# Repacking the pairwise-interaction rows into twelve couples and three loose features, with full 32-row quadrants and three layer-1 chunks

A Trainium2 kernel in raw Bass, reviewed for correctness before it was run.

## The reference

~~~python
import numpy as np
import jax
import jax.numpy as jnp
def _softmax(x, axis=-1):
    return jax.nn.softmax(x, axis=axis)
def _gelu(x):
    return jax.nn.gelu(x, approximate=True)
def _silu(x):
    return jax.nn.silu(x)
def _sigmoid(x):
    return jax.nn.sigmoid(x)
def _layernorm(x, axis=-1, eps=1e-05):
    m = jnp.mean(x, axis=axis, keepdims=True)
    v = jnp.var(x, axis=axis, keepdims=True)
    return (x - m) / jnp.sqrt(v + eps)
def _scatter_add(tgt, idx, src, axis=0):
    return tgt.at[idx].add(src)
def _segment_sum(src, seg, n):
    return jax.ops.segment_sum(src, seg, n)
kernel_name = 'mk_dlrm_tower_d1_rec_r8_a03df4'
def setup_inputs(seed: int=0):
    np.random.seed(seed)
    _w = jnp.asarray
    def _rec_inputs():
        import jax
        import jax.numpy as jnp
        _tk = jax.random.key(seed)
        ids = jnp.stack([jax.random.randint(jax.random.fold_in(_tk, 200 + f), (512,), 0, v, jnp.int32) for f, v in enumerate([125000, 1000, 12500, 12500, 1250, 12500, 1250, 1000, 1000, 1000, 1000, 1000, 12500, 1000, 1000, 1000, 1250, 12500, 1000, 1250, 1250, 1250, 12500, 12500, 12500, 1000])], axis=1)
        tbl_0 = 0.05 * jax.random.normal(jax.random.fold_in(_tk, 500 + 0), (125000, 128), jnp.float32)
        tbl_1 = 0.05 * jax.random.normal(jax.random.fold_in(_tk, 500 + 1), (1000, 128), jnp.float32)
        tbl_2 = 0.05 * jax.random.normal(jax.random.fold_in(_tk, 500 + 2), (12500, 128), jnp.float32)
        tbl_3 = 0.05 * jax.random.normal(jax.random.fold_in(_tk, 500 + 3), (12500, 128), jnp.float32)
        tbl_4 = 0.05 * jax.random.normal(jax.random.fold_in(_tk, 500 + 4), (1250, 128), jnp.float32)
        tbl_5 = 0.05 * jax.random.normal(jax.random.fold_in(_tk, 500 + 5), (12500, 128), jnp.float32)
        tbl_6 = 0.05 * jax.random.normal(jax.random.fold_in(_tk, 500 + 6), (1250, 128), jnp.float32)
        tbl_7 = 0.05 * jax.random.normal(jax.random.fold_in(_tk, 500 + 7), (1000, 128), jnp.float32)
        tbl_8 = 0.05 * jax.random.normal(jax.random.fold_in(_tk, 500 + 8), (1000, 128), jnp.float32)
        tbl_9 = 0.05 * jax.random.normal(jax.random.fold_in(_tk, 500 + 9), (1000, 128), jnp.float32)
        tbl_10 = 0.05 * jax.random.normal(jax.random.fold_in(_tk, 500 + 10), (1000, 128), jnp.float32)
        tbl_11 = 0.05 * jax.random.normal(jax.random.fold_in(_tk, 500 + 11), (1000, 128), jnp.float32)
        tbl_12 = 0.05 * jax.random.normal(jax.random.fold_in(_tk, 500 + 12), (12500, 128), jnp.float32)
        tbl_13 = 0.05 * jax.random.normal(jax.random.fold_in(_tk, 500 + 13), (1000, 128), jnp.float32)
        tbl_14 = 0.05 * jax.random.normal(jax.random.fold_in(_tk, 500 + 14), (1000, 128), jnp.float32)
        tbl_15 = 0.05 * jax.random.normal(jax.random.fold_in(_tk, 500 + 15), (1000, 128), jnp.float32)
        tbl_16 = 0.05 * jax.random.normal(jax.random.fold_in(_tk, 500 + 16), (1250, 128), jnp.float32)
        tbl_17 = 0.05 * jax.random.normal(jax.random.fold_in(_tk, 500 + 17), (12500, 128), jnp.float32)
        tbl_18 = 0.05 * jax.random.normal(jax.random.fold_in(_tk, 500 + 18), (1000, 128), jnp.float32)
        tbl_19 = 0.05 * jax.random.normal(jax.random.fold_in(_tk, 500 + 19), (1250, 128), jnp.float32)
        tbl_20 = 0.05 * jax.random.normal(jax.random.fold_in(_tk, 500 + 20), (1250, 128), jnp.float32)
        tbl_21 = 0.05 * jax.random.normal(jax.random.fold_in(_tk, 500 + 21), (1250, 128), jnp.float32)
        tbl_22 = 0.05 * jax.random.normal(jax.random.fold_in(_tk, 500 + 22), (12500, 128), jnp.float32)
        tbl_23 = 0.05 * jax.random.normal(jax.random.fold_in(_tk, 500 + 23), (12500, 128), jnp.float32)
        tbl_24 = 0.05 * jax.random.normal(jax.random.fold_in(_tk, 500 + 24), (12500, 128), jnp.float32)
        tbl_25 = 0.05 * jax.random.normal(jax.random.fold_in(_tk, 500 + 25), (1000, 128), jnp.float32)
        _rk = jax.random.fold_in(_tk, 7)
        r_dense_features = -0.000520686 + 1.00062 * jax.random.normal(jax.random.fold_in(_rk, 101), (512, 128), jnp.float32)
        W_top1 = 0.0405887 * jax.random.normal(jax.random.fold_in(_tk, 801), (607, 512), jnp.float32)
        W_top2 = 0.0441942 * jax.random.normal(jax.random.fold_in(_tk, 802), (512, 256), jnp.float32)
        W_top3 = 0.0625 * jax.random.normal(jax.random.fold_in(_tk, 803), (256, 1), jnp.float32)
        b_top1 = jnp.zeros((512,), jnp.float32)
        b_top2 = jnp.zeros((256,), jnp.float32)
        return (r_dense_features, ids, tbl_0, tbl_1, tbl_2, tbl_3, tbl_4, tbl_5, tbl_6, tbl_7, tbl_8, tbl_9, tbl_10, tbl_11, tbl_12, tbl_13, tbl_14, tbl_15, tbl_16, tbl_17, tbl_18, tbl_19, tbl_20, tbl_21, tbl_22, tbl_23, tbl_24, tbl_25, W_top1, b_top1, W_top2, b_top2, W_top3)
    r_dense_features, ids, tbl_0, tbl_1, tbl_2, tbl_3, tbl_4, tbl_5, tbl_6, tbl_7, tbl_8, tbl_9, tbl_10, tbl_11, tbl_12, tbl_13, tbl_14, tbl_15, tbl_16, tbl_17, tbl_18, tbl_19, tbl_20, tbl_21, tbl_22, tbl_23, tbl_24, tbl_25, W_top1, b_top1, W_top2, b_top2, W_top3 = _rec_inputs()
    def _L0_rec_setup():
        import jax, jax.numpy as jnp
        import numpy as np
        F = 26
        N = F + 1
        _TRIU_I, _TRIU_J = np.triu_indices(N, k=1)
        key = jax.random.key(seed)
        k1, k2 = jax.random.split(key)
        B, D = (2048, 128)
        dense_features = jax.random.normal(k1, (B, D), dtype=jnp.float32)
        sparse_features = jax.random.normal(k2, (B, F, D), dtype=jnp.float32)
        return {'dense_features': dense_features, 'sparse_features': sparse_features}
    _L0_rec_all = _L0_rec_setup()
    _L0_rec_in = {k: v for k, v in _L0_rec_all.items() if k in ()}
    del _L0_rec_all
    return {'r_dense_features': r_dense_features, 'ids': ids, 'tbl_0': tbl_0, 'tbl_1': tbl_1, 'tbl_2': tbl_2, 'tbl_3': tbl_3, 'tbl_4': tbl_4, 'tbl_5': tbl_5, 'tbl_6': tbl_6, 'tbl_7': tbl_7, 'tbl_8': tbl_8, 'tbl_9': tbl_9, 'tbl_10': tbl_10, 'tbl_11': tbl_11, 'tbl_12': tbl_12, 'tbl_13': tbl_13, 'tbl_14': tbl_14, 'tbl_15': tbl_15, 'tbl_16': tbl_16, 'tbl_17': tbl_17, 'tbl_18': tbl_18, 'tbl_19': tbl_19, 'tbl_20': tbl_20, 'tbl_21': tbl_21, 'tbl_22': tbl_22, 'tbl_23': tbl_23, 'tbl_24': tbl_24, 'tbl_25': tbl_25, 'W_top1': W_top1, 'b_top1': b_top1, 'W_top2': W_top2, 'b_top2': b_top2, 'W_top3': W_top3}
def reference(r_dense_features, ids, tbl_0, tbl_1, tbl_2, tbl_3, tbl_4, tbl_5, tbl_6, tbl_7, tbl_8, tbl_9, tbl_10, tbl_11, tbl_12, tbl_13, tbl_14, tbl_15, tbl_16, tbl_17, tbl_18, tbl_19, tbl_20, tbl_21, tbl_22, tbl_23, tbl_24, tbl_25, W_top1, b_top1, W_top2, b_top2, W_top3):
    import jax
    import jax.numpy as jnp
    def _L0_rec_ref(dense_features, sparse_features):
        import jax, jax.numpy as jnp
        import numpy as np
        F = 26
        N = F + 1
        _TRIU_I, _TRIU_J = np.triu_indices(N, k=1)
        combined = jnp.concatenate([dense_features[:, None, :], sparse_features], axis=1)
        interactions = jnp.einsum('bnd,bmd->bnm', combined, combined)
        interactions_flat = interactions[:, _TRIU_I, _TRIU_J]
        return jnp.concatenate([dense_features, interactions_flat], axis=1)
    e = jnp.stack([tbl_0[ids[:, 0]], tbl_1[ids[:, 1]], tbl_2[ids[:, 2]], tbl_3[ids[:, 3]], tbl_4[ids[:, 4]], tbl_5[ids[:, 5]], tbl_6[ids[:, 6]], tbl_7[ids[:, 7]], tbl_8[ids[:, 8]], tbl_9[ids[:, 9]], tbl_10[ids[:, 10]], tbl_11[ids[:, 11]], tbl_12[ids[:, 12]], tbl_13[ids[:, 13]], tbl_14[ids[:, 14]], tbl_15[ids[:, 15]], tbl_16[ids[:, 16]], tbl_17[ids[:, 17]], tbl_18[ids[:, 18]], tbl_19[ids[:, 19]], tbl_20[ids[:, 20]], tbl_21[ids[:, 21]], tbl_22[ids[:, 22]], tbl_23[ids[:, 23]], tbl_24[ids[:, 24]], tbl_25[ids[:, 25]]], axis=1)
    z = _L0_rec_ref(r_dense_features, e)
    z = z.reshape(z.shape[0], -1)
    h = jnp.concatenate([z, r_dense_features], axis=1)
    h = jnp.maximum(h @ W_top1 + b_top1, 0.0)
    h = jnp.maximum(h @ W_top2 + b_top2, 0.0)
    y = h @ W_top3
    return y
_drawn_inputs = setup_inputs
def setup_inputs(seed=0):
    import zlib
    import numpy as np
    out = dict(_drawn_inputs(seed))
    spreads = {'b_top1': (0.0, 0.1), 'b_top2': (0.0, 0.1)}
    factors = {}
    for name, (base, spread) in spreads.items():
        noise = np.random.default_rng([zlib.crc32(name.encode()), seed]).standard_normal(out[name].shape)
        drawn = base * np.exp(spread * noise) if base else spread * noise
        out[name] = jnp.asarray(drawn.astype(out[name].dtype))
    for name, factor in factors.items():
        out[name] = (out[name] * factor).astype(out[name].dtype)
    return out
~~~

## The kernel before

This version passed the check below.

~~~python
from contextlib import ExitStack
import concourse.bass as bass
from concourse import mybir
ALU = mybir.AluOpType
ACT = mybir.ActivationFunctionType
F32 = mybir.dt.float32
F32R = mybir.dt.float32r
I32 = mybir.dt.int32
P = 128
QUAD = 32
TABLES = 26
FEATURES = TABLES + 1
H1, H2 = 512, 256
M1, M2 = H1 // P, H2 // P
ONEHOT = [1, 7, 8, 9, 10, 11, 13, 14]
GATHERED = [f for f in range(TABLES) if f not in ONEHOT]
SLOTS = [0] + [f + 1 for f in GATHERED] + [f + 1 for f in ONEHOT] + [0]
DENSE_AGAIN = FEATURES
FIRST_ONEHOT = 1 + len(GATHERED)
PER_GROUP = 4
GROUPS = -(-len(GATHERED) // PER_GROUP)
RING = 8
TBL_P = 125
TBL_RING = 3
VEC_RING = 8
ACT_EVERY = 5
ACT_RING = 4
LENGTH = {"dense": 9, "onehot": 35, "group": 4, "gram": 17, "l1": 11, "l2": 9, "l3": 4}
GATHER, START, LANDING = 10.4, 72, 50
WARM_UP = 14
COUPLES = TABLES // 2
CHUNKS = -(-COUPLES // 4)
BLOCK = 4
GRAM_ROWS = (BLOCK - 1) * QUAD + FEATURES + 1
PART = 8
PARTS = P // (PART * BLOCK)
def pair_row(a, b):
    i, j = min(a, b), max(a, b)
    return P + i * FEATURES - i * (i + 1) // 2 + j - i - 1
def takes_second(slot, u):
    if slot == 0 or slot == DENSE_AGAIN:
        return slot == DENSE_AGAIN
    v, second = divmod(slot - 1, 2)
    return bool(second) if v > u else not second
def pe_order(tiles):
    order, clock = [], START
    groups = [("group", t, g) for t in range(tiles) for g in range(GROUPS)]
    landing = {(t, g): LANDING + GATHER * (t * len(GATHERED) + min((g + 1) * PER_GROUP, len(GATHERED)))
               for _, t, g in groups}
    def run(step):
        nonlocal clock
        order.append(step)
        clock += LENGTH[step[0]]
        while groups and landing[groups[0][1:]] <= clock:
            order.append(groups.pop(0))
            clock += LENGTH["group"]
    for h in range(len(ONEHOT)):
        run(("onehot", h, 0))
        if h == 0:
            run(("dense", 0, 0))
    layers = []
    for t in range(tiles):
        while layers and landing[t, GROUPS - 1] > clock:
            run(layers.pop(0))
        while groups and groups[0][1] <= t:
            clock = max(clock, landing[groups[0][1:]])
            run(groups.pop(0))
        for k in range(PARTS):
            run(("gram", t, k))
            while layers and (k == PARTS - 1 or layers[0][0] == "l3" or
                              layers[0][0] == "l1" and layers[0][2] < (1, 3, 4)[k]):
                run(layers.pop(0))
        last_l3 = [("l3", t - 1, 0)] if t else []
        layers = last_l3 + [("l1", t, m) for m in range(M1)] + [("l2", t, m) for m in range(M2)]
    layers[0:2] = layers[1::-1]
    for step in layers + [("l3", tiles - 1, 0)]:
        run(step)
    return order
def dlrm_tower_kernel(nc, dense, ids, ids_rows, tables, w_pairs, w_dense, w_top2, columns, second, out):
    B = dense.shape[0]
    TILES = B // P
    NH = len(ONEHOT)
    DEPTH = tables[ONEHOT[0]].shape[0] // TBL_P
    order = pe_order(TILES)
    units = [s for s in order if s[0] in ("dense", "group", "l3")]
    unit_of = {s: n for n, s in enumerate(units)}
    act_tiles = [n for n in range(NH * DEPTH) if n % ACT_EVERY == ACT_EVERY - 1]
    vec_tiles = [n for n in range(NH * DEPTH) if n % ACT_EVERY != ACT_EVERY - 1]
    def group_tables(g):
        return range(g * PER_GROUP, min((g + 1) * PER_GROUP, len(GATHERED)))
    ctx = ExitStack()
    with ctx:
        def sb(name, shape, dt=F32):
            return ctx.enter_context(nc.sbuf_tensor(name, shape, dt))
        def pb(name, shape, dt=F32):
            return ctx.enter_context(nc.psum_tensor(name, shape, dt))
        def sem(name):
            return ctx.enter_context(nc.semaphore(name))
        feat = sb("feat", [P, B, QUAD])
        dense_rows = sb("dense_rows", [P, TILES, P])
        dense_t = sb("dense_t", [P, B])
        rows = sb("rows", [P, RING, PER_GROUP, P])
        ids_sb = sb("ids_sb", [P, TILES, TABLES], I32)
        ident = sb("ident", [P, P])
        ids_all = sb("ids_all", [P, NH, B], I32)
        row_no_i = sb("row_no_i", [P, DEPTH], I32)
        row_no = sb("row_no", [P, DEPTH])
        minus_row_no = sb("minus_row_no", [P, DEPTH])
        tbl = sb("tbl", [P, TBL_RING, DEPTH, P])
        tbl_hi = sb("tbl_hi", [P, TBL_RING, DEPTH, P], F32R)
        tbl_lo = sb("tbl_lo", [P, TBL_RING, DEPTH, P], F32R)
        vec_onehot = sb("vec_onehot", [P, VEC_RING, B], F32R)
        act_onehot = sb("act_onehot", [P, ACT_RING, B], F32R)
        distance = sb("distance", [P, 2, B])
        w1 = sb("w1", [P, CHUNKS, H1])
        wd2 = sb("wd2", [P, 2, H1])
        wd = wd2[:, 0, :]
        y = wd2[0:1, 1, :]
        w2 = sb("w2", [P, M1, H2])
        columns_sb = sb("columns_sb", [P, M2 + M1 + M2])
        w3, b1, b2 = columns_sb[:, 0:M2], columns_sb[:, M2:M2 + M1], columns_sb[:, M2 + M1:]
        second_sb = sb("second_sb", [P, CHUNKS, PART], I32)
        pairs = sb("pairs", [P, 2, CHUNKS, P])
        h1 = sb("h1", [P, M1, P])
        h2 = sb("h2", [P, M2, P])
        unit_ps = [pb(f"unit_ps{i}", [P, B]) for i in range(2)]
        gram_ps = [pb(f"gram_ps{i}", [P, PART, P]) for i in range(2)]
        mlp_ps = [pb(f"mlp_ps{i}", [P, 4, P]) for i in range(2)]
        rows_landed = [sem(f"rows_landed{r}") for r in range(RING)]
        ids_landed = sem("ids_landed")
        ids_all_landed = [sem(f"ids_all_landed{h}") for h in range(NH)]
        dense_landed = sem("dense_landed")
        tbl_landed = [sem(f"tbl_landed{r}") for r in range(TBL_RING)]
        w1_landed = sem("w1_landed")
        wd_landed = sem("wd_landed")
        w2_landed = sem("w2_landed")
        columns_landed = sem("columns_landed")
        second_landed = sem("second_landed")
        ident_zeroed = sem("ident_zeroed")
        ident_ready = sem("ident_ready")
        iota_ready = sem("iota_ready")
        row_no_ready = sem("row_no_ready")
        pads_zeroed = sem("pads_zeroed")
        pairs_zeroed = sem("pairs_zeroed")
        wd_ready = sem("wd_ready")
        unit_ready = sem("unit_ready")
        unit_stored = sem("unit_stored")
        product_ready = sem("product_ready")
        product_stored = sem("product_stored")
        tbl_hi_ready = sem("tbl_hi_ready")
        tbl_lo_ready = sem("tbl_lo_ready")
        vec_onehot_ready = sem("vec_onehot_ready")
        vec_onehot_used = sem("vec_onehot_used")
        distance_ready = sem("distance_ready")
        act_onehot_ready = sem("act_onehot_ready")
        act_onehot_used = sem("act_onehot_used")
        gram_ready = sem("gram_ready")
        first_stored = sem("first_stored")
        second_stored = sem("second_stored")
        l1_ready = sem("l1_ready")
        h1_stored = sem("h1_stored")
        l2_ready = sem("l2_ready")
        h2_stored = sem("h2_stored")
        out_written = sem("out_written")
        block = ctx.enter_context(nc.Block())
        def halves(h):
            return [slice(0, DEPTH // 2), slice(DEPTH // 2, DEPTH)] if h == 0 else [slice(0, DEPTH)]
        def released(tiles, i, used):
            if tiles[i] % DEPTH == DEPTH - 1:
                return product_ready, tiles[i] // DEPTH + 1
            return used, sum(n % DEPTH != DEPTH - 1 for n in tiles[:i + 1])
        def product_bank(h):
            return gram_ps[h % 2][:, 0:B // P, :].rearrange("p a x -> p (a x)")
        def couple_parts(s, which, part, t):
            lo = s * QUAD + part * PART
            for q in range(4):
                n = len(range(q, COUPLES, 4))
                c0 = s * TABLES + 2 * q + which
                src = gram_ps[part % 2][QUAD * s:QUAD * s + FEATURES + 1, :, c0:c0 + 8 * (n - 1) + 1:8]
                dst = pairs[QUAD * q:QUAD * q + FEATURES + 1, t % 2, 0:n, lo:lo + PART]
                yield dst, src.rearrange("p x c -> p c x"), second_sb[QUAD * q:QUAD * q + FEATURES + 1, 0:n, :]
        @block.sync
        def _(sp):
            def load_table(h):
                if h >= TBL_RING:
                    sp.wait_ge(tbl_lo_ready, h - TBL_RING + 2)
                src = tables[ONEHOT[h]].rearrange("(p k) d -> p k d", k=DEPTH)
                even = TBL_P // 16 * 16
                sp.dma_start(tbl[0:even, h % TBL_RING, :, :], src[0:even]).then_inc(tbl_landed[h % TBL_RING], 16)
                sp.dma_start(tbl[even:TBL_P, h % TBL_RING, :, :], src[even:TBL_P]).then_inc(tbl_landed[h % TBL_RING], 16)
            def load_ids(h):
                sp.dma_start(ids_all[:, h, :], ids_rows[h:h + 1, :].broadcast_to((P, B)))\
                    .then_inc(ids_all_landed[h], 16)
            sp.dma_start(ids_sb[:, :, :], ids.rearrange("p (t f) -> p t f", t=TILES)).then_inc(ids_landed, 16)
            load_table(0)
            load_ids(0)
            load_table(1)
            load_ids(1)
            sp.dma_start(dense_rows[:, :, :], dense.rearrange("(t p) d -> p t d", p=P)).then_inc(dense_landed, 16)
            for h in range(2, NH):
                load_table(h)
                load_ids(h)
            sp.dma_start(second_sb[:, :, :], second.rearrange("p (c x) -> p c x", c=CHUNKS)).then_inc(second_landed, 16)
            sp.dma_start(wd2[:, :, :], w_dense.rearrange("(a p) n -> p a n", p=P)).then_inc(wd_landed, 16)
            sp.wait_ge(product_ready, NH - 2)
            for c in range(CHUNKS):
                sp.dma_start(w1[:, c, :], w_pairs[:, c * H1:(c + 1) * H1]).then_inc(w1_landed, 16)
            sp.dma_start(w2[:, :, :], w_top2.rearrange("(k p) n -> p k n", p=P)).then_inc(w2_landed, 16)
            sp.dma_start(columns_sb[:, :], columns).then_inc(columns_landed, 16)
            sp.wait_ge(unit_stored, len(units))
            sp.dma_start(out.rearrange("(a b) n -> a (b n)", a=1), y[:, :]).then_inc(out_written, 16)
            sp.wait_ge(out_written, 16)
        @block.gpsimd
        def _(pool):
            nc.gpsimd.memset(ident[:, :], 0.0).then_inc(ident_zeroed, 1)
            nc.gpsimd.iota(row_no_i[:, :], [[1, DEPTH]], base=0, channel_multiplier=DEPTH).then_inc(iota_ready, 1)
            pool.wait_ge(ident_zeroed, 1)
            nc.gpsimd.affine_select(out=ident[:, :], in_=ident[:, :], compare_op=ALU.not_equal, fill=1.0,
                                    base=0, pattern=[[-1, P]], channel_multiplier=1).then_inc(ident_ready, 1)
            pool.wait_ge(ids_landed, 16)
            for n in range(TILES * GROUPS):
                t, g = divmod(n, GROUPS)
                if n >= RING:
                    pool.wait_ge(unit_ready, unit_of[("group",) + divmod(n - RING, GROUPS)] + 1)
                for k, i in enumerate(group_tables(g)):
                    f = GATHERED[i]
                    nc.gpsimd.indirect_dma_start(
                        out=rows[:, n % RING, k, :], out_offset=None, in_=tables[f],
                        in_offset=bass.IndirectOffsetOnAxis(ap=ids_sb[:, t, f:f + 1], axis=0),
                    ).then_inc(rows_landed[n % RING], 16)
        @block.scalar
        def _(act):
            def table_hi(h):
                act.wait_ge(tbl_landed[h % TBL_RING], 32 * (h // TBL_RING + 1))
                if h >= TBL_RING:
                    act.wait_ge(product_ready, h - TBL_RING + 1)
                for ks in halves(h):
                    nc.scalar.activation(tbl_hi[0:TBL_P, h % TBL_RING, ks, :], tbl[0:TBL_P, h % TBL_RING, ks, :],
                                         ACT.Copy).then_inc(tbl_hi_ready, 1)
            def onehot_tiles(h):
                if h == 0:
                    act.wait_ge(row_no_ready, 2)
                act.wait_ge(ids_all_landed[h], 16)
                mine = [(i, n % DEPTH) for i, n in enumerate(act_tiles) if n // DEPTH == h]
                for i, k in mine:
                    if i >= 2:
                        act.wait_ge(act_onehot_ready, i - 1)
                    nc.scalar.activation(distance[0:TBL_P, i % 2, :], ids_all[0:TBL_P, h, :], ACT.Square,
                                         bias=minus_row_no[0:TBL_P, k:k + 1]).then_inc(distance_ready, 1)
                for i, k in mine:
                    if i >= ACT_RING:
                        act.wait_ge(*released(act_tiles, i - ACT_RING, act_onehot_used))
                    act.wait_ge(distance_ready, i + 1)
                    nc.scalar.activation(act_onehot[0:TBL_P, i % ACT_RING, :], distance[0:TBL_P, i % 2, :], ACT.Relu,
                                         bias=1.0, scale=-1.0).then_inc(act_onehot_ready, 1)
            table_hi(0)
            onehot_tiles(0)
            table_hi(1)
            for step in order:
                kind, a, b = step
                if kind == "onehot":
                    if a + 1 < NH:
                        onehot_tiles(a + 1)
                    if a + 2 < NH:
                        table_hi(a + 2)
                    act.wait_ge(product_ready, a + 1)
                    nc.scalar.activation(feat[:, :, FIRST_ONEHOT + a], product_bank(a), ACT.Copy)\
                        .then_inc(product_stored, 1)
                elif kind in ("dense", "group"):
                    ps = unit_ps[unit_of[step] % 2]
                    act.wait_ge(unit_ready, unit_of[step] + 1)
                    if kind == "dense":
                        nc.scalar.activation(dense_t[:, :].rearrange("p (t s x) -> p t s x", t=TILES, s=BLOCK),
                                             ps[:, :].rearrange("p (t x s) -> p t s x", t=TILES, s=BLOCK), ACT.Copy)
                        nc.scalar.activation(feat[:, :, 0], ps[:, :], ACT.Copy)
                        last = nc.scalar.activation(feat[:, :, DENSE_AGAIN], ps[:, :], ACT.Copy)
                    else:
                        n, s = len(group_tables(b)), 1 + group_tables(b)[0]
                        last = nc.scalar.activation(feat[:, a * P:(a + 1) * P, s:s + n],
                                                    ps[:, 0:n * P].rearrange("p (k x) -> p x k", x=P), ACT.Copy)
                    last.then_inc(unit_stored, 1)
                elif kind == "gram":
                    act.wait_ge(gram_ready, PARTS * a + b + 1)
                    if a == 0 and b == 0:
                        act.wait_ge(pairs_zeroed, 1)
                    if a >= 2 and b == 0:
                        act.wait_ge(l1_ready, M1 * (a - 1))
                    for s in range(4):
                        for dst, src, _ in couple_parts(s, 0, b, a):
                            last = nc.scalar.activation(dst, src, ACT.Copy)
                        last.then_inc(first_stored, 1)
                elif kind == "l1":
                    act.wait_ge(l1_ready, M1 * a + b + 1)
                    if a == 0 and b == 0:
                        act.wait_ge(columns_landed, 16)
                    if a and b == 0:
                        act.wait_ge(l2_ready, M2 * a)
                    nc.scalar.activation(h1[:, b, :], mlp_ps[b % 2][:, 0, :], ACT.Relu, bias=b1[:, b:b + 1])\
                        .then_inc(h1_stored, 1)
                elif kind == "l2":
                    act.wait_ge(l2_ready, M2 * a + b + 1)
                    if a and b == 0:
                        act.wait_ge(unit_ready, unit_of["l3", a - 1, 0] + 1)
                    nc.scalar.activation(h2[:, b, :], mlp_ps[b % 2][:, 1, :], ACT.Relu, bias=b2[:, b:b + 1])\
                        .then_inc(h2_stored, 1)
                elif kind == "l3":
                    act.wait_ge(unit_ready, unit_of[step] + 1)
                    if a == 0:
                        act.wait_ge(wd_ready, 1)
                    nc.scalar.activation(y[:, a * P:(a + 1) * P].rearrange("p (x s) -> p s x", s=BLOCK),
                                         unit_ps[unit_of[step] % 2][0:1, 0:P].rearrange("p (s x) -> p s x", s=BLOCK),
                                         ACT.Copy).then_inc(unit_stored, 1)
        @block.vector
        def _(dve):
            dve.wait_ge(iota_ready, 1)
            nc.vector.tensor_copy(row_no[:, :], row_no_i[:, :]).then_inc(row_no_ready, 1)
            nc.vector.tensor_scalar(minus_row_no[:, :], row_no_i[:, :], -1.0, None, ALU.mult).then_inc(row_no_ready, 1)
            nc.vector.memset(pairs[:, :, :, :], 0.0).then_inc(pairs_zeroed, 1)
            nc.vector.memset(feat[:, :, FEATURES + 1:QUAD], 0.0).then_inc(pads_zeroed, 1)
            dve.wait_ge(row_no_ready, 2)
            for h in range(NH):
                if h >= TBL_RING:
                    dve.wait_ge(product_ready, h - TBL_RING + 1)
                for c, ks in enumerate(halves(h)):
                    dve.wait_ge(tbl_hi_ready, h + 1 + min(h, 1) + c)
                    nc.vector.tensor_tensor(tbl_lo[0:TBL_P, h % TBL_RING, ks, :], tbl[0:TBL_P, h % TBL_RING, ks, :],
                                            tbl_hi[0:TBL_P, h % TBL_RING, ks, :].bitcast(F32), ALU.subtract)\
                        .then_inc(tbl_lo_ready, 1)
                    dve.wait_ge(ids_all_landed[h], 16)
                    for i, n in enumerate(vec_tiles):
                        k = n % DEPTH
                        if n // DEPTH != h or not ks.start <= k < ks.stop:
                            continue
                        if i >= VEC_RING:
                            dve.wait_ge(*released(vec_tiles, i - VEC_RING, vec_onehot_used))
                        nc.vector.tensor_scalar(vec_onehot[0:TBL_P, i % VEC_RING, :], ids_all[0:TBL_P, h, :],
                                                row_no[0:TBL_P, k:k + 1], None, ALU.is_equal)\
                            .then_inc(vec_onehot_ready, 1)
            dve.wait_ge(wd_landed, 16)
            nc.vector.tensor_tensor(wd[:, :], wd2[:, 0, :], wd2[:, 1, :], ALU.add).then_inc(wd_ready, 1)
            dve.wait_ge(second_landed, 16)
            for t in range(TILES):
                for part in range(PARTS):
                    for s in range(4):
                        dve.wait_ge(first_stored, 4 * (PARTS * t + part) + s + 1)
                        for dst, src, mask in couple_parts(s, 1, part, t):
                            last = nc.vector.copy_predicated(dst, mask, src)
                    last.then_inc(second_stored, 1)
        @block.tensor
        def _(pe):
            pe.wait_ge(ident_ready, 1)
            for _ in range(WARM_UP):
                nc.tensor.matmul(unit_ps[0][:, 0:P], ident[:, :], ident[:, :], start=True, stop=True)
            def bank(step):
                u = unit_of[step]
                if u >= 2:
                    pe.wait_ge(unit_stored, u - 1)
                return unit_ps[u % 2]
            def dense_unit():
                pe.wait_ge(dense_landed, 16)
                ps = bank(("dense", 0, 0))
                for t in range(TILES):
                    last = nc.tensor.transpose(ps[:, t * P:(t + 1) * P], dense_rows[:, t, :], ident[:, :])
                last.then_inc(unit_ready, 1)
            def group(t, g):
                n = t * GROUPS + g
                ps = bank(("group", t, g))
                pe.wait_ge(rows_landed[n % RING],
                           sum(16 * len(group_tables(m % GROUPS)) for m in range(n % RING, n + 1, RING)))
                for k in range(len(group_tables(g))):
                    last = nc.tensor.transpose(ps[:, k * P:(k + 1) * P], rows[:, n % RING, k, :], ident[:, :])
                last.then_inc(unit_ready, 1)
            def onehot_product(h):
                if h >= 2:
                    pe.wait_ge(product_stored, h - 1)
                for k in range(DEPTH):
                    if k in (ks.start for ks in halves(h)):
                        pe.wait_ge(tbl_lo_ready, h + 1 + min(h, 1) + k // (DEPTH // 2))
                    n = h * DEPTH + k
                    if n in act_tiles:
                        i = act_tiles.index(n)
                        pe.wait_ge(act_onehot_ready, i + 1)
                        tile, used = act_onehot[0:TBL_P, i % ACT_RING, :], act_onehot_used
                    else:
                        i = vec_tiles.index(n)
                        pe.wait_ge(vec_onehot_ready, i + 1)
                        tile, used = vec_onehot[0:TBL_P, i % VEC_RING, :], vec_onehot_used
                    nc.tensor.matmul(product_bank(h), tbl_hi[0:TBL_P, h % TBL_RING, k, :], tile,
                                     start=(k == 0), stop=False)
                    nc.tensor.matmul(product_bank(h), tbl_lo[0:TBL_P, h % TBL_RING, k, :], tile,
                                     start=False, stop=(k == DEPTH - 1))\
                        .then_inc(product_ready if k == DEPTH - 1 else used, 1)
            def gram(t, part):
                n = PARTS * t + part
                if part == 0:
                    if t == 0:
                        pe.wait_ge(pads_zeroed, 1)
                        pe.wait_ge(product_stored, NH)
                    pe.wait_ge(unit_stored, unit_of["group", t, GROUPS - 1] + 1)
                if n >= 2:
                    pe.wait_ge(second_stored, n - 1)
                for x in range(PART):
                    b = t * P + (part * PART + x) * BLOCK
                    last = nc.tensor.matmul(gram_ps[part % 2][0:GRAM_ROWS, x, 0:BLOCK * TABLES],
                                            feat[:, b:b + BLOCK, :].rearrange("p s f -> p (s f)")[:, 0:GRAM_ROWS],
                                            feat[:, b:b + BLOCK, 1:FEATURES], start=True, stop=True)
                last.then_inc(gram_ready, 1)
            def layer1(t, m):
                if t == 0 and m == 0:
                    pe.wait_ge(w1_landed, 16 * CHUNKS)
                    pe.wait_ge(wd_ready, 1)
                if t and m < 2:
                    pe.wait_ge(h2_stored, M2 * (t - 1) + m + 1)
                if m >= 2:
                    pe.wait_ge(h1_stored, M1 * t + m - 1)
                ps = mlp_ps[m % 2][:, 0, :]
                nc.tensor.matmul(ps, wd[:, m * P:(m + 1) * P], dense_t[:, t * P:(t + 1) * P], start=True, stop=False)
                if m == 0:
                    pe.wait_ge(second_stored, PARTS * (t + 1))
                for c in range(CHUNKS):
                    k = QUAD * min(4, COUPLES - 4 * c)
                    last = nc.tensor.matmul(ps, w1[0:k, c, m * P:(m + 1) * P], pairs[0:k, t % 2, c, :],
                                            start=False, stop=(c == CHUNKS - 1))
                last.then_inc(l1_ready, 1)
            def layer2(t, m):
                if t == 0 and m == 0:
                    pe.wait_ge(w2_landed, 16)
                for k in range(M1):
                    if m == 0:
                        pe.wait_ge(h1_stored, M1 * t + max(k + 1, M1 - 1))
                    last = nc.tensor.matmul(mlp_ps[m % 2][:, 1, :], w2[:, k, m * P:(m + 1) * P], h1[:, k, :],
                                            start=(k == 0), stop=(k == M1 - 1))
                last.then_inc(l2_ready, 1)
            def layer3(t):
                ps = bank(("l3", t, 0))
                for k in range(M2):
                    pe.wait_ge(h2_stored, M2 * t + k + 1)
                    last = nc.tensor.matmul(ps[0:1, 0:P], w3[:, k:k + 1], h2[:, k, :],
                                            start=(k == 0), stop=(k == M2 - 1))
                last.then_inc(unit_ready, 1)
            for kind, a, b in order:
                if kind == "dense":
                    dense_unit()
                elif kind == "group":
                    group(a, b)
                elif kind == "onehot":
                    onehot_product(a)
                elif kind == "gram":
                    gram(a, b)
                elif kind == "l1":
                    layer1(a, b)
                elif kind == "l2":
                    layer2(a, b)
                elif kind == "l3":
                    layer3(a)
def kernel(**inputs):
    import numpy as np
    from concourse import bacc
    from concourse.bass_utils import run_bass_kernel_spmd
    nc = bacc.Bacc("TRN2", target_bir_lowering=False, num_devices=1)
    arrays = {}
    def arg(name, a):
        a = np.ascontiguousarray(a)
        arrays[name] = a
        return nc.dram_tensor(name, a.shape, mybir.dt.from_np(a.dtype), kind="ExternalInput").ap()
    given = {k: np.asarray(v) for k, v in inputs.items()}
    B = given["ids"].shape[0]
    w_top1 = given["W_top1"]
    w_pairs = np.zeros((P, CHUNKS, H1), w_top1.dtype)
    second = np.zeros((P, CHUNKS, PART), np.int32)
    for u in range(COUPLES):
        c, q = divmod(u, 4)
        for slot in range(FEATURES + 1):
            other = 1 + 2 * u + int(takes_second(slot, u))
            second[QUAD * q + slot, c] = takes_second(slot, u)
            if slot != 2 + 2 * u:
                w_pairs[QUAD * q + slot, c] = w_top1[pair_row(SLOTS[slot], SLOTS[other])]
    dense = arg("dense", given["r_dense_features"])
    ids = arg("ids", given["ids"].reshape(B // P, P, TABLES).transpose(1, 0, 2).reshape(P, -1))
    ids_rows = arg("ids_rows", given["ids"].T[ONEHOT])
    tables = [arg(f"tbl_{f}_dram", given[f"tbl_{f}"]) for f in range(TABLES)]
    args = [
        arg("w_pairs", w_pairs.reshape(P, -1)),
        arg("w_dense", np.concatenate([w_top1[:P], w_top1[-P:]])),
        arg("w_top2", given["W_top2"]),
        arg("columns", np.concatenate([given[k].reshape(-1, P).T for k in ("W_top3", "b_top1", "b_top2")], axis=1)),
        arg("second", second.reshape(P, -1)),
    ]
    out = nc.dram_tensor("out", (B, 1), F32, kind="ExternalOutput").ap()
    dlrm_tower_kernel(nc, dense, ids, ids_rows, tables, *args, out)
    r = run_bass_kernel_spmd(nc, [arrays], core_ids=[0])
    return r.results[0]["out"]
~~~

## The change

The interaction stage now pairs 24 of the 27 features into 12 couples, so layer 1 contracts three full 128-row chunks instead of three full ones and a remainder. The other three features (dense and the first two one-hot tables) stay loose. Repeats of them fill the spare slots 27 to 31 of each sample's 32-slot block, so every gram row is real data and the zero fills of `feat` and `pairs` can go. The three pairs among the loose features go into rows 30 and 31 of quadrant 0 through one extra predicated copy per sample group, and the host lays out `w_pairs` and `masks` to match.

~~~diff
--- before.py
+++ after.py
@@ -13,11 +13,14 @@
 H1, H2 = 512, 256
 M1, M2 = H1 // P, H2 // P
 ONEHOT = [1, 7, 8, 9, 10, 11, 13, 14]
 GATHERED = [f for f in range(TABLES) if f not in ONEHOT]
-SLOTS = [0] + [f + 1 for f in GATHERED] + [f + 1 for f in ONEHOT] + [0]
-DENSE_AGAIN = FEATURES
-FIRST_ONEHOT = 1 + len(GATHERED)
+SLOTS = [0] + [f + 1 for f in GATHERED] + [f + 1 for f in ONEHOT[2:] + ONEHOT[:2]]
+COUPLES = (FEATURES - 3) // 2
+LOOSE = [0, 2 * COUPLES + 1, 2 * COUPLES + 2]
+SLOTS += [SLOTS[s] for s in LOOSE] + [SLOTS[LOOSE[0]], SLOTS[LOOSE[2]]]
+def onehot_slot(h):
+    return LOOSE[1 + h] if h < 2 else 1 + len(GATHERED) + h - 2
 PER_GROUP = 4
 GROUPS = -(-len(GATHERED) // PER_GROUP)
 RING = 8
 TBL_P = 125
@@ -27,22 +30,27 @@
 ACT_RING = 4
 LENGTH = {"dense": 9, "onehot": 35, "group": 4, "gram": 17, "l1": 11, "l2": 9, "l3": 4}
 GATHER, START, LANDING = 10.4, 72, 50
 WARM_UP = 14
-COUPLES = TABLES // 2
-CHUNKS = -(-COUPLES // 4)
+CHUNKS = COUPLES // 4
 BLOCK = 4
-GRAM_ROWS = (BLOCK - 1) * QUAD + FEATURES + 1
 PART = 8
 PARTS = P // (PART * BLOCK)
 def pair_row(a, b):
     i, j = min(a, b), max(a, b)
     return P + i * FEATURES - i * (i + 1) // 2 + j - i - 1
 def takes_second(slot, u):
-    if slot == 0 or slot == DENSE_AGAIN:
-        return slot == DENSE_AGAIN
+    if slot in LOOSE or slot >= FEATURES:
+        return FEATURES <= slot < FEATURES + len(LOOSE)
     v, second = divmod(slot - 1, 2)
     return bool(second) if v > u else not second
+def pair_of_row(slot, u):
+    if slot >= FEATURES + len(LOOSE):
+        a = LOOSE[0] if slot == QUAD - 2 else LOOSE[2]
+        b = {0: LOOSE[1], 4: LOOSE[2]}.get(u, a)
+    else:
+        a, b = slot, 1 + 2 * u + int(takes_second(slot, u))
+    return None if SLOTS[a] == SLOTS[b] or slot == 2 + 2 * u else (a, b)
 def pe_order(tiles):
     order, clock = [], START
     groups = [("group", t, g) for t in range(tiles) for g in range(GROUPS)]
     landing = {(t, g): LANDING + GATHER * (t * len(GATHERED) + min((g + 1) * PER_GROUP, len(GATHERED)))
@@ -75,9 +83,9 @@
     layers[0:2] = layers[1::-1]
     for step in layers + [("l3", tiles - 1, 0)]:
         run(step)
     return order
-def dlrm_tower_kernel(nc, dense, ids, ids_rows, tables, w_pairs, w_dense, w_top2, columns, second, out):
+def dlrm_tower_kernel(nc, dense, ids, ids_rows, tables, w_pairs, w_dense, w_top2, columns, masks, out):
     B = dense.shape[0]
     TILES = B // P
     NH = len(ONEHOT)
     DEPTH = tables[ONEHOT[0]].shape[0] // TBL_P
@@ -118,9 +126,9 @@
         y = wd2[0:1, 1, :]
         w2 = sb("w2", [P, M1, H2])
         columns_sb = sb("columns_sb", [P, M2 + M1 + M2])
         w3, b1, b2 = columns_sb[:, 0:M2], columns_sb[:, M2:M2 + M1], columns_sb[:, M2 + M1:]
-        second_sb = sb("second_sb", [P, CHUNKS, PART], I32)
+        masks_sb = sb("masks_sb", [P, CHUNKS + 2, PART], I32)
         pairs = sb("pairs", [P, 2, CHUNKS, P])
         h1 = sb("h1", [P, M1, P])
         h2 = sb("h2", [P, M2, P])
         unit_ps = [pb(f"unit_ps{i}", [P, B]) for i in range(2)]
@@ -134,15 +142,14 @@
         w1_landed = sem("w1_landed")
         wd_landed = sem("wd_landed")
         w2_landed = sem("w2_landed")
         columns_landed = sem("columns_landed")
-        second_landed = sem("second_landed")
+        masks_landed = sem("masks_landed")
         ident_zeroed = sem("ident_zeroed")
         ident_ready = sem("ident_ready")
         iota_ready = sem("iota_ready")
         row_no_ready = sem("row_no_ready")
-        pads_zeroed = sem("pads_zeroed")
-        pairs_zeroed = sem("pairs_zeroed")
+        repeats_stored = sem("repeats_stored")
         wd_ready = sem("wd_ready")
         unit_ready = sem("unit_ready")
         unit_stored = sem("unit_stored")
         product_ready = sem("product_ready")
@@ -173,13 +180,18 @@
             return gram_ps[h % 2][:, 0:B // P, :].rearrange("p a x -> p (a x)")
         def couple_parts(s, which, part, t):
             lo = s * QUAD + part * PART
             for q in range(4):
-                n = len(range(q, COUPLES, 4))
                 c0 = s * TABLES + 2 * q + which
-                src = gram_ps[part % 2][QUAD * s:QUAD * s + FEATURES + 1, :, c0:c0 + 8 * (n - 1) + 1:8]
-                dst = pairs[QUAD * q:QUAD * q + FEATURES + 1, t % 2, 0:n, lo:lo + PART]
-                yield dst, src.rearrange("p x c -> p c x"), second_sb[QUAD * q:QUAD * q + FEATURES + 1, 0:n, :]
+                src = gram_ps[part % 2][QUAD * s:QUAD * (s + 1), :, c0:c0 + 8 * (CHUNKS - 1) + 1:8]
+                dst = pairs[QUAD * q:QUAD * (q + 1), t % 2, :, lo:lo + PART]
+                yield dst, src.rearrange("p x c -> p c x"), masks_sb[QUAD * q:QUAD * (q + 1), 0:CHUNKS, :]
+        def loose_part(s, part, t):
+            lo = s * QUAD + part * PART
+            c0 = s * TABLES + LOOSE[1] - 1
+            src = gram_ps[part % 2][QUAD * s:QUAD * (s + 1), :, c0:c0 + 2]
+            return (pairs[0:QUAD, t % 2, 0:2, lo:lo + PART], masks_sb[0:QUAD, CHUNKS:CHUNKS + 2, :],
+                    src.rearrange("p x c -> p c x"))
         @block.sync
         def _(sp):
             def load_table(h):
                 if h >= TBL_RING:
@@ -199,9 +211,9 @@
             sp.dma_start(dense_rows[:, :, :], dense.rearrange("(t p) d -> p t d", p=P)).then_inc(dense_landed, 16)
             for h in range(2, NH):
                 load_table(h)
                 load_ids(h)
-            sp.dma_start(second_sb[:, :, :], second.rearrange("p (c x) -> p c x", c=CHUNKS)).then_inc(second_landed, 16)
+            sp.dma_start(masks_sb[:, :, :], masks.rearrange("p (c x) -> p c x", x=PART)).then_inc(masks_landed, 16)
             sp.dma_start(wd2[:, :, :], w_dense.rearrange("(a p) n -> p a n", p=P)).then_inc(wd_landed, 16)
             sp.wait_ge(product_ready, NH - 2)
             for c in range(CHUNKS):
                 sp.dma_start(w1[:, c, :], w_pairs[:, c * H1:(c + 1) * H1]).then_inc(w1_landed, 16)
@@ -263,27 +275,24 @@
                         onehot_tiles(a + 1)
                     if a + 2 < NH:
                         table_hi(a + 2)
                     act.wait_ge(product_ready, a + 1)
-                    nc.scalar.activation(feat[:, :, FIRST_ONEHOT + a], product_bank(a), ACT.Copy)\
+                    nc.scalar.activation(feat[:, :, onehot_slot(a)], product_bank(a), ACT.Copy)\
                         .then_inc(product_stored, 1)
                 elif kind in ("dense", "group"):
                     ps = unit_ps[unit_of[step] % 2]
                     act.wait_ge(unit_ready, unit_of[step] + 1)
                     if kind == "dense":
                         nc.scalar.activation(dense_t[:, :].rearrange("p (t s x) -> p t s x", t=TILES, s=BLOCK),
                                              ps[:, :].rearrange("p (t x s) -> p t s x", t=TILES, s=BLOCK), ACT.Copy)
-                        nc.scalar.activation(feat[:, :, 0], ps[:, :], ACT.Copy)
-                        last = nc.scalar.activation(feat[:, :, DENSE_AGAIN], ps[:, :], ACT.Copy)
+                        last = nc.scalar.activation(feat[:, :, 0], ps[:, :], ACT.Copy)
                     else:
                         n, s = len(group_tables(b)), 1 + group_tables(b)[0]
                         last = nc.scalar.activation(feat[:, a * P:(a + 1) * P, s:s + n],
                                                     ps[:, 0:n * P].rearrange("p (k x) -> p x k", x=P), ACT.Copy)
                     last.then_inc(unit_stored, 1)
                 elif kind == "gram":
                     act.wait_ge(gram_ready, PARTS * a + b + 1)
-                    if a == 0 and b == 0:
-                        act.wait_ge(pairs_zeroed, 1)
                     if a >= 2 and b == 0:
                         act.wait_ge(l1_ready, M1 * (a - 1))
                     for s in range(4):
                         for dst, src, _ in couple_parts(s, 0, b, a):
@@ -314,10 +323,8 @@
         def _(dve):
             dve.wait_ge(iota_ready, 1)
             nc.vector.tensor_copy(row_no[:, :], row_no_i[:, :]).then_inc(row_no_ready, 1)
             nc.vector.tensor_scalar(minus_row_no[:, :], row_no_i[:, :], -1.0, None, ALU.mult).then_inc(row_no_ready, 1)
-            nc.vector.memset(pairs[:, :, :, :], 0.0).then_inc(pairs_zeroed, 1)
-            nc.vector.memset(feat[:, :, FEATURES + 1:QUAD], 0.0).then_inc(pads_zeroed, 1)
             dve.wait_ge(row_no_ready, 2)
             for h in range(NH):
                 if h >= TBL_RING:
                     dve.wait_ge(product_ready, h - TBL_RING + 1)
@@ -335,17 +342,25 @@
                             dve.wait_ge(*released(vec_tiles, i - VEC_RING, vec_onehot_used))
                         nc.vector.tensor_scalar(vec_onehot[0:TBL_P, i % VEC_RING, :], ids_all[0:TBL_P, h, :],
                                                 row_no[0:TBL_P, k:k + 1], None, ALU.is_equal)\
                             .then_inc(vec_onehot_ready, 1)
+            dve.wait_ge(unit_stored, unit_of["dense", 0, 0] + 1)
+            dve.wait_ge(product_stored, 2)
+            n = FEATURES
+            nc.vector.tensor_copy(feat[:, :, n], feat[:, :, LOOSE[0]]).then_inc(repeats_stored, 1)
+            nc.vector.tensor_copy(feat[:, :, n + 1:n + 3], feat[:, :, LOOSE[1]:LOOSE[2] + 1]).then_inc(repeats_stored, 1)
+            nc.vector.tensor_copy(feat[:, :, n + 3:n + 5], feat[:, :, LOOSE[0]:LOOSE[2] + 1:LOOSE[2]])\
+                .then_inc(repeats_stored, 1)
             dve.wait_ge(wd_landed, 16)
             nc.vector.tensor_tensor(wd[:, :], wd2[:, 0, :], wd2[:, 1, :], ALU.add).then_inc(wd_ready, 1)
-            dve.wait_ge(second_landed, 16)
+            dve.wait_ge(masks_landed, 16)
             for t in range(TILES):
                 for part in range(PARTS):
                     for s in range(4):
                         dve.wait_ge(first_stored, 4 * (PARTS * t + part) + s + 1)
                         for dst, src, mask in couple_parts(s, 1, part, t):
-                            last = nc.vector.copy_predicated(dst, mask, src)
+                            nc.vector.copy_predicated(dst, mask, src)
+                        last = nc.vector.copy_predicated(*loose_part(s, part, t))
                     last.then_inc(second_stored, 1)
         @block.tensor
         def _(pe):
             pe.wait_ge(ident_ready, 1)
@@ -393,17 +408,17 @@
             def gram(t, part):
                 n = PARTS * t + part
                 if part == 0:
                     if t == 0:
-                        pe.wait_ge(pads_zeroed, 1)
+                        pe.wait_ge(repeats_stored, 3)
                         pe.wait_ge(product_stored, NH)
                     pe.wait_ge(unit_stored, unit_of["group", t, GROUPS - 1] + 1)
                 if n >= 2:
                     pe.wait_ge(second_stored, n - 1)
                 for x in range(PART):
                     b = t * P + (part * PART + x) * BLOCK
-                    last = nc.tensor.matmul(gram_ps[part % 2][0:GRAM_ROWS, x, 0:BLOCK * TABLES],
-                                            feat[:, b:b + BLOCK, :].rearrange("p s f -> p (s f)")[:, 0:GRAM_ROWS],
+                    last = nc.tensor.matmul(gram_ps[part % 2][:, x, 0:BLOCK * TABLES],
+                                            feat[:, b:b + BLOCK, :].rearrange("p s f -> p (s f)"),
                                             feat[:, b:b + BLOCK, 1:FEATURES], start=True, stop=True)
                 last.then_inc(gram_ready, 1)
             def layer1(t, m):
                 if t == 0 and m == 0:
@@ -417,10 +432,9 @@
                 nc.tensor.matmul(ps, wd[:, m * P:(m + 1) * P], dense_t[:, t * P:(t + 1) * P], start=True, stop=False)
                 if m == 0:
                     pe.wait_ge(second_stored, PARTS * (t + 1))
                 for c in range(CHUNKS):
-                    k = QUAD * min(4, COUPLES - 4 * c)
-                    last = nc.tensor.matmul(ps, w1[0:k, c, m * P:(m + 1) * P], pairs[0:k, t % 2, c, :],
+                    last = nc.tensor.matmul(ps, w1[:, c, m * P:(m + 1) * P], pairs[:, t % 2, c, :],
                                             start=False, stop=(c == CHUNKS - 1))
                 last.then_inc(l1_ready, 1)
             def layer2(t, m):
                 if t == 0 and m == 0:
@@ -466,16 +480,17 @@
     given = {k: np.asarray(v) for k, v in inputs.items()}
     B = given["ids"].shape[0]
     w_top1 = given["W_top1"]
     w_pairs = np.zeros((P, CHUNKS, H1), w_top1.dtype)
-    second = np.zeros((P, CHUNKS, PART), np.int32)
+    masks = np.zeros((P, CHUNKS + 2, PART), np.int32)
+    masks[QUAD - 2:QUAD, CHUNKS:] = 1
     for u in range(COUPLES):
         c, q = divmod(u, 4)
-        for slot in range(FEATURES + 1):
-            other = 1 + 2 * u + int(takes_second(slot, u))
-            second[QUAD * q + slot, c] = takes_second(slot, u)
-            if slot != 2 + 2 * u:
-                w_pairs[QUAD * q + slot, c] = w_top1[pair_row(SLOTS[slot], SLOTS[other])]
+        for slot in range(QUAD):
+            masks[QUAD * q + slot, c] = takes_second(slot, u)
+            pair = pair_of_row(slot, u)
+            if pair:
+                w_pairs[QUAD * q + slot, c] = w_top1[pair_row(SLOTS[pair[0]], SLOTS[pair[1]])]
     dense = arg("dense", given["r_dense_features"])
     ids = arg("ids", given["ids"].reshape(B // P, P, TABLES).transpose(1, 0, 2).reshape(P, -1))
     ids_rows = arg("ids_rows", given["ids"].T[ONEHOT])
     tables = [arg(f"tbl_{f}_dram", given[f"tbl_{f}"]) for f in range(TABLES)]
@@ -483,9 +498,9 @@
         arg("w_pairs", w_pairs.reshape(P, -1)),
         arg("w_dense", np.concatenate([w_top1[:P], w_top1[-P:]])),
         arg("w_top2", given["W_top2"]),
         arg("columns", np.concatenate([given[k].reshape(-1, P).T for k in ("W_top3", "b_top1", "b_top2")], axis=1)),
-        arg("second", second.reshape(P, -1)),
+        arg("masks", masks.reshape(P, -1)),
     ]
     out = nc.dram_tensor("out", (B, 1), F32, kind="ExternalOutput").ap()
     dlrm_tower_kernel(nc, dense, ids, ids_rows, tables, *args, out)
     r = run_bass_kernel_spmd(nc, [arrays], core_ids=[0])
~~~

## The check

The check is the build for the chip, then a run in the instruction-level simulator with its race detector on. The run must end, and the outputs must be finite and agree with the reference within bounds. The ways it can end:

A. it passes
B. a data race: two accesses to the same memory (SBUF, PSUM or DRAM) that nothing orders, a PSUM bank conflict among them
C. a semaphore race: a wait that different increments can meet, or an increment or clear that is not ordered with a wait and can change what the wait sees
D. deadlock or hang: instructions wait on each other for ever, whether the build finds the cycle, the simulator stops, or the run times out
E. NaN or inf turns up in an output or on the way
F. wrong values: finite, but they differ from the reference by more than the check allows
G. a read of memory that was never written or still holds another tile's data, or an access out of bounds
H. the build refuses the kernel: no space, an operand or instruction that the hardware rules do not allow, or a check of the builder such as low-precision accumulation
I. the chip stops the program with an error

## The review, before the run

**Index maps.**
- `COUPLES` = 12, `CHUNKS` = 3 and `LOOSE` = [0, 25, 26]. `SLOTS` has 1+18+6+2+3+2 = 32 entries.
- `onehot_slot` gives 25, 26, then 19 to 24, which matches `ONEHOT[2:] + ONEHOT[:2]`.
- Couples give 12 inner pairs and 66·4 = 264 cross pairs. Slots 0/25/26 take the first column of each couple and 27/28/29 the second, which is 72 more.
- `loose_part` reads columns 24 and 25 of a sample, which are slots 25 and 26, into chunks 0 and 1 of quadrant 0 (u = 0 and u = 4). Rows 30 and 31 hold slots 0 and 26, so they yield (0,25), (26,25) and (0,26). The fourth entry is (26,26); `pair_of_row` returns None and its weight stays zero.
- The total is 276+72+3 = 351, each pair once.
- `takes_second` is False for rows 30 and 31, so the couple masks leave them alone.

**Uninitialised reads.**
- `feat` slots 0, 1–18, 19–24 and 25–26 come from ACT. Slots 27, 28–29 and 30–31 come from the three DVE copies over all of B.
- The slice `0:27:26` yields two elements, 0 and 26.
- ACT's first copy writes all 32 rows of every quadrant and all three chunks of `pairs`. The removed memset is therefore not missed, and unused rows are finite against zero weights.

**Ordering of the new copies.**
- `group(0,0)` lands at 91.6, before clock 107, so it precedes dense. The wait on `unit_of["dense", 0, 0] + 1` is therefore `unit_stored >= 2`. ACT alone increments that semaphore, in program order.
- `product_stored >= 2` covers slots 25 and 26.
- PE waits for `repeats_stored` 3, against three increments. It also waits for `product_stored` 8 and the last group of the tile.
- DVE reaches these waits after all its one-hot work, and ACT needs nothing from the repeats to satisfy them. There is no cycle.
- ACT may still be writing other `feat` slots during the copies. The bytes are disjoint but interleaved. The passing version already had ACT and DVE writing interleaved strips of `pairs` at once.

**PSUM.**
- Eight banks are used, as before. Each gram matmul writes 104 columns inside one bank.
- DVE's `loose_part` stays in quadrant s while ACT may be in s+1, so they do not collide.
- `second_stored` now rides on the loose copy of s = 3, the last DVE reader, so PE's `wait_ge(second_stored, n - 1)` and layer 1 are covered.

**Other shapes and semaphores.**
- `masks_sb` is [128, 5, 8]; its DMA gives 16 against a wait of 16.
- `w1` takes three DMAs, 48 against `16 * CHUNKS`.
- Reuse of `pairs[t % 2]` is still held by `l1_ready` for a ≥ 2.
- Predicated-copy operands agree at [32, 3, 8] and [32, 2, 8], with mask and destination in the same start quadrant.
- SBUF use shrinks. Values are exact fp32 copies, so the numerics are as before.

**Least trusted place.** `last = nc.vector.copy_predicated(*loose_part(s, part, t))` writes `pairs[0:32, t % 2, 0:2, lo:lo+8]`. The q = 0 couple copy, four DVE instructions earlier, wrote the same region, and no semaphore stands between them.

The masks make the written elements disjoint, but the access patterns overlap. On one in-order Vector queue a write after a write keeps its order. The Trainium skill's VectorE page reports staleness only for a same-engine read after a write, and says one intervening op removes it. The warm-up matmuls already overwrite one PSUM region repeatedly on one engine without waits.

Against that, the code elsewhere guards same-engine reuse explicitly, as with `distance` on ACT. A detector that demands a semaphore for any same-engine overlap, or counts the predicated destination as a read, would report a race here.

Chances: A 0.58, B 0.29, C 0.02, D 0.02, E 0.01, F 0.04, G 0.02, H 0.02, I 0.00.
Forecast: A.

## The result

The version failed with a data race.

~~~text
RaceCondition: Single-core race (core 0)
WRITE(pairs) without proper synchronization with prior op WRITE(pairs) which is DVE instruction #68, but this WRITE is only synchronized with DVE instructions through #66.
Prior Instruction I-958 : DVE CopyPredicated wait:S[first_stored]>=1 out=[dt.float32@pairs_set:[[768, 32], [128, 3], [1, 8]]] in=[dt.int32@masks_sb_set:[[40, 32], [1, 24]], dt.float32@gram_ps0_set+1:[[1024, 32], [8, 3], [128, 8]]] 
Current Instruction I-962 : DVE CopyPredicated out=[dt.float32@pairs_set:[[768, 32], [128, 2], [1, 8]]] in=[dt.int32@masks_sb_set+24:[[40, 32], [1, 16]], dt.float32@gram_ps0_set+24:[[1024, 32], [1, 2], [128, 8]]] 
~~~

## The repair

A later version passed the same check. Against the failing version:

~~~diff
--- before.py
+++ after.py
@@ -163,6 +163,7 @@
         act_onehot_used = sem("act_onehot_used")
         gram_ready = sem("gram_ready")
         first_stored = sem("first_stored")
+        quadrant_stored = sem("quadrant_stored")
         second_stored = sem("second_stored")
         l1_ready = sem("l1_ready")
         h1_stored = sem("h1_stored")
@@ -357,8 +358,11 @@
                 for part in range(PARTS):
                     for s in range(4):
                         dve.wait_ge(first_stored, 4 * (PARTS * t + part) + s + 1)
-                        for dst, src, mask in couple_parts(s, 1, part, t):
-                            nc.vector.copy_predicated(dst, mask, src)
+                        for q, (dst, src, mask) in enumerate(couple_parts(s, 1, part, t)):
+                            copy = nc.vector.copy_predicated(dst, mask, src)
+                            if q == 0:
+                                copy.then_inc(quadrant_stored, 1)
+                        dve.wait_ge(quadrant_stored, 4 * (PARTS * t + part) + s + 1)
                         last = nc.vector.copy_predicated(*loose_part(s, part, t))
                     last.then_inc(second_stored, 1)
         @block.tensor
~~~

## Which parts matter

Each of these was run through the same check:

- only the part of the repair at lines 166 to 166 (from `second_stored = sem("second_stored")`) of the failing version: failed with a data race, as before

## Why

The fault is in the Vector engine's gram loop. `loose_part` writes `pairs[0:QUAD, t % 2, 0:2, lo:lo + PART]`. In the same trip the q = 0 copy from `couple_parts` writes `pairs[0:32, t % 2, :, lo:lo + PART]`. The second footprint contains the first: the same 32 partitions, the same 8 columns, and chunks 0 and 1 of 3. In the code they run as `nc.vector.copy_predicated(dst, mask, src)` four times (q = 0 to 3), then `last = nc.vector.copy_predicated(*loose_part(s, part, t))`. Nothing waits in between.

The message fits this exactly. I-958 has output `[[768, 32], [128, 3], [1, 8]]` with no offset and waits on `first_stored` >= 1, so it is the q = 0 copy at t = 0, part = 0, s = 0. I-962, four instructions later, has output `[[768, 32], [128, 2], [1, 8]]` and is the loose copy of the same trip.

The numbers count out too:

- 2 row-number instructions.
- 9 `tbl_lo` subtractions, two for h = 0 and one for each of the other seven tables.
- 52 one-hot tiles. There are 8 · 8 = 64, of which Scalar makes 12.
- 3 repeat copies, which brings the total to 66.
- The `wd` addition is #67, and the first predicated copy is #68.

The chain `repeats_stored` → PE → `gram_ready` → Scalar → `first_stored` → Vector proves the end of the third repeat copy, #66. No semaphore reports #68, so the loose copy is "only synchronized with DVE instructions through #66".

The checker compares access patterns. The masks do separate the elements: couple masks are 0 in rows 30 and 31 of quadrant 0, and loose masks are 1 only there. That does not enter the comparison. Program order on the engine did not count as ordering for these two writes either.

The version before had no such pair. Its four predicated copies went to different partitions, and different s and part go to different columns. Reuse of a buffer two tiles later was ordered through `l1_ready`, Scalar and `first_stored`. Its `pairs` memset was ordered through `pairs_zeroed`, Scalar and `first_stored`.

In the repair, `copy.then_inc(quadrant_stored, 1)` on the q = 0 copy and `dve.wait_ge(quadrant_stored, 4 * (PARTS * t + part) + s + 1)` before the loose copy remove the fault. There is one increment per (t, part, s), and the threshold counts those trips. The wait can therefore pass only after this trip's q = 0 copy has completed. Quadrants 1 to 3 need no increment, because the loose copy does not write partitions 32 to 127 of `pairs`.

The declaration of `quadrant_stored` is needed only so that the other lines can name it. Run alone it failed with the same race. The increment and the wait were not run apart.

The wait gives a real completion order, so it is a cure rather than a silencer. Whether the order was needed for right values is not settled. Nothing shown says whether `copy_predicated` reads and rewrites unselected destination elements or leaves them untouched. If it leaves them untouched, the two copies write disjoint bytes.

## On a chip

Harm on a chip is not shown and looks unlikely: by the code's masks the two copies select different rows, and three Vector instructions stand between them. The Trainium skill's page "VectorE: DVE Perf Modes" measures stale data for a same-engine read after a write with no semaphore, and says one intervening Vector instruction removes it; it gives no such measurement for a write after a write. How a predicated copy treats unselected elements is not shown, so safety is not proven.

## The review in hindsight

The review named the cause exactly as its least trusted place: the overlap with the q = 0 copy, and "no semaphore stands between them". It then chose A and gave B 0.29.

The step that went wrong is the weight put on "On one in-order Vector queue a write after a write keeps its order." The result does not show that sentence false of the chip, but it does not bear on whether the race detector accepts queue order on the Vector engine; the review raised that doubt and did not settle it. The precedent offered, that the warm-up matmuls "already overwrite one PSUM region repeatedly on one engine without waits", concerns the Tensor engine only.

The better search was for a Vector or Scalar instruction in the passing version that overlaps an earlier write of its own engine without a wait. There is none. `distance` is guarded by `act_onehot_ready` and `distance_ready`, `row_no` by `row_no_ready`, and `tbl_lo` and `vec_onehot` by PE's semaphores; the `pairs` memset was ordered through Scalar. The loose copy was the first such unguarded overlap on either of those two engines.

Disjoint masks were also weighed as protection, although the masks are input data and the access patterns overlap. The index maps, the `unit_stored >= 2` count and the other orderings were right.

## What to carry to other kernels

When a change adds a Vector or Scalar instruction whose output overlaps what the same engine wrote a few instructions earlier, find the semaphore that reports the earlier write complete and check that the new instruction is ordered behind a wait on it, or behind an explicit drain. In hand-synchronised code this race check did not accept Vector program order between two overlapping writes. Judge the overlap by access patterns, not by masks: here predicated copies whose masks select disjoint elements still counted as overlapping writes, because their access patterns overlapped. Do not carry a precedent over from another engine; unguarded overwrites by matmuls passed here, and overlapping Vector writes did not.
